# A change to a kernel

A Trainium2 kernel in raw Bass. Each change is traced through the code before it is run; then its result is given, and at the end why.

## The inputs

From the reference program:

~~~python
kernel_name = 'mk_conv_preact_d1_conv_nchw128_225164'
_drawn_inputs = setup_inputs
def setup_inputs(seed: int = 0):
    np.random.seed(seed)
    _w = jnp.asarray
    def _rec_inputs():
        import jax
        import jax.numpy as jnp
        _gk = jax.random.key(seed)
        x = -0.0002091 + 1 * jax.random.normal(jax.random.fold_in(_gk, 1), (64, 128, 56, 56), jnp.float32)
        return x
    x = _rec_inputs()
    def _L0_conv_setup():
        import jax, jax.numpy as jnp
        import numpy as np
        BN_EPS = 1e-05
        def binary_activation(x):
            out_fwd = jnp.sign(x)
            m1 = (x < -1.0).astype(x.dtype)
            m2 = (x < 0.0).astype(x.dtype)
            m3 = (x < 1.0).astype(x.dtype)
            out1 = -1.0 * m1 + (x * x + 2.0 * x) * (1.0 - m1)
            out2 = out1 * m2 + (-x * x + 2.0 * x) * (1.0 - m2)
            out3 = out2 * m3 + 1.0 * (1.0 - m3)
            return jax.lax.stop_gradient(out_fwd - out3) + out3
        def binary_conv3x3(x, w, stride=1):
            scale = jax.lax.stop_gradient(jnp.mean(jnp.abs(w), axis=(1, 2, 3), keepdims=True))
            bw_no_grad = jax.lax.stop_gradient(scale * jnp.sign(w))
            cw = jnp.clip(w, -1.0, 1.0)
            bw = bw_no_grad - jax.lax.stop_gradient(cw) + cw
            return jax.lax.conv_general_dilated(x, bw, window_strides=(stride, stride), padding=[(1, 1), (1, 1)], dimension_numbers=('NCHW', 'OIHW', 'NCHW'))
        def batchnorm_inference(y, gamma, beta, mean, var):
            inv = gamma * jax.lax.rsqrt(var + BN_EPS)
            return y * inv[None, :, None, None] + (beta - mean * inv)[None, :, None, None]
        key = jax.random.key(seed)
        k1, k2, k3 = jax.random.split(key, 3)
        N, Cin, Cout, H, W = (64, 128, 128, 56, 56)
        x = jax.random.normal(k1, (N, Cin, H, W), dtype=jnp.float32)
        weight = jax.random.normal(k2, (Cout, Cin, 3, 3), dtype=jnp.float32) * 0.1
        gamma = jnp.ones((Cout,), dtype=jnp.float32)
        beta = jnp.zeros((Cout,), dtype=jnp.float32)
        bn_mean = jnp.zeros((Cout,), dtype=jnp.float32)
        bn_var = jax.random.uniform(k3, (Cout,), dtype=jnp.float32)
        return {'x': x, 'weight': weight, 'gamma': gamma, 'beta': beta, 'bn_mean': bn_mean, 'bn_var': bn_var}
    _L0_conv_all = _L0_conv_setup()
    _L0_conv_in = {k: v for k, v in _L0_conv_all.items() if k in ('weight', 'gamma', 'beta', 'bn_mean', 'bn_var', )}
    del _L0_conv_all
    return {
        "x": x,
        "L0_conv_weight": _L0_conv_in["weight"],
        "L0_conv_gamma": _L0_conv_in["gamma"],
        "L0_conv_beta": _L0_conv_in["beta"],
        "L0_conv_bn_mean": _L0_conv_in["bn_mean"],
        "L0_conv_bn_var": _L0_conv_in["bn_var"],
    }
def setup_inputs(seed=0):
    import zlib
    import numpy as np
    out = dict(_drawn_inputs(seed))
    spreads = {'L0_conv_gamma': (1.0, 0.2), 'L0_conv_beta': (0.0, 0.513), 'L0_conv_bn_mean': (0.0, 0.328)}
    factors = {}
    for name, (base, spread) in spreads.items():
        noise = np.random.default_rng([zlib.crc32(name.encode()), seed]).standard_normal(out[name].shape)
        drawn = base * np.exp(spread * noise) if base else spread * noise
        out[name] = jnp.asarray(drawn.astype(out[name].dtype))
    for name, factor in factors.items():
        out[name] = (out[name] * factor).astype(out[name].dtype)
    return out
~~~

## The kernel

This version passes the check below.

~~~python
from contextlib import ExitStack
import concourse.bass as bass
from concourse import mybir
F32 = mybir.dt.float32
F32R = mybir.dt.float32r
BF16 = mybir.dt.bfloat16
FP16 = mybir.dt.float16
FP8 = mybir.dt.float8e4
ALU = mybir.AluOpType
ACT = mybir.ActivationFunctionType
AX_X = mybir.AxisListType.X
GN_EPS = 1e-5
BN_EPS = 1e-5
GROUPS = 32
B = 3072.0
def gn_binary_conv_kernel(nc: bass.Bass, x: bass.AP, weight: bass.AP, gamma: bass.AP, beta: bass.AP,
                          bn_mean: bass.AP, bn_var: bass.AP, out: bass.AP):
    N, C, H, W = x.shape
    O, _, KH, KW = weight.shape
    assert C == 128 and O == 128 and KH == 3 and KW == 3 and H % 8 == 0 and N % 2 == 0
    CG = C // GROUPS
    HW = H * W
    TAPS = KH * KW
    TERMS = C * TAPS
    assert 2 * TERMS < B and TERMS * (B + 1) < 2 ** 24
    UNIT = 2.0 ** -20
    TICK = 2.0 ** -24
    assert TERMS < 2048 and B * UNIT / TICK < 65504
    P = N // 2
    NB = 6
    ROWS = 8
    CHUNK = ROWS * W
    CHUNKS = H // ROWS
    GR = [(0, 4), (4, 7)]
    G = len(GR)
    PKR = [(0, 28), (28, 56)]
    PKN = len(PKR)
    PIECE = 448
    DPIECES = HW // PIECE
    TUP = 2 * DPIECES
    JP = 2
    JN = HW // JP
    WP = W + 2
    TURNS = 4
    assert CHUNKS == 7 and CHUNK <= 512 and DPIECES * PIECE == HW and JP * JN == HW
    x_v = x.rearrange("n c h w -> n c (h w)")
    out_v = out.rearrange("n c h w -> n c (h w)")
    w_v = weight.rearrange("o c kh kw -> o (c kh kw)")
    taps = [(ky, kx) for ky in range(KH) for kx in range(KW)]
    def there(n):
        return 0 <= n < P
    with ExitStack() as ctx:
        def sb(name, shape, dt=F32):
            return ctx.enter_context(nc.sbuf_tensor(name, shape, dt))
        def psum(name, shape, dt=F32):
            return ctx.enter_context(nc.psum_tensor(name, shape, dt))
        def sem(name):
            return ctx.enter_context(nc.semaphore(name))
        xt = [sb(f"xt{i}", [C, 2, HW]) for i in range(NB)]
        s = sb("s", [C, 2, H, W], FP8)
        pk = [sb(f"pk{i}", [C, H + 2, WP], F32R) for i in range(2)]
        bot = sb("bot", [O, HW], FP16)
        junk = sb("junk", [C, HW], FP8)
        tuples = [sb(f"tuples{i}", [C, TUP, 3]) for i in range(2)]
        chan = [sb(f"chan{i}", [C, 2, 3]) for i in range(2)]
        spread = sb("spread", [C, 2, CG, 3])
        group = [sb(f"group{i}", [C, 2, 2]) for i in range(2)]
        vare = sb("vare", [C, 2])
        rstd = sb("rstd", [C, 2])
        xscale = sb("xscale", [C, 2])
        mr = sb("mr", [C, 2])
        xbias = sb("xbias", [C, 2])
        ident = sb("ident", [C, C], BF16)
        negb = sb("negb", [C, C], FP16)
        same = sb("same", [C, GROUPS, CG])
        place = sb("place", [C, CG])
        halfneg = sb("halfneg", [C, 2])
        gneps = sb("gneps", [C, 2])
        one = sb("one", [C, 2])
        wraw = xt[NB - 1][:, 1, 0:C * TAPS]
        wsign = xt[NB - 1][:, 1, C * TAPS:C * TAPS * 3 // 2].bitcast(BF16).rearrange("o (c t) -> o c t", t=TAPS)
        wT = sb("wT", [C, TAPS, O], F32R)
        wsum = sb("wsum", [O, 1])
        bn = sb("bn", [O, 4])
        bnvare = sb("bnvare", [O, 1])
        bnr = sb("bnr", [O, 1])
        inv = sb("inv", [O, 1])
        minv = sb("minv", [O, 1])
        obias = sb("obias", [O, 2])
        wmean = sb("wmean", [O, 2])
        oscale = [sb(f"oscale{i}", [O, 1]) for i in range(2)]
        conv = psum("conv", [O, CHUNKS, 512])
        small = psum("small", [C, 512])
        x_loaded = [[sem(f"x_loaded{i}_{h}") for h in range(2)] for i in range(NB)]
        stored = [[sem(f"stored{i}_{h}") for h in range(2)] for i in range(NB)]
        w_loaded = sem("w_loaded")
        bn_loaded = sem("bn_loaded")
        pool_step = sem("pool_step")
        ident_ready = sem("ident_ready")
        same_ready = sem("same_ready")
        bn_ready = sem("bn_ready")
        w_signed = sem("w_signed")
        w_turned = sem("w_turned")
        w_ready = sem("w_ready")
        const_ready = sem("const_ready")
        place_ready = sem("place_ready")
        wmean_ready = sem("wmean_ready")
        oscale_ready = sem("oscale_ready")
        act_mean = sem("act_mean")
        act_square = sem("act_square")
        pieces_done = sem("pieces_done")
        chan_ready = sem("chan_ready")
        spread_ready = sem("spread_ready")
        summed = sem("summed")
        group_ready = sem("group_ready")
        vare_ready = sem("vare_ready")
        rstd_ready = sem("rstd_ready")
        mr_ready = sem("mr_ready")
        affine_ready = sem("affine_ready")
        signed = sem("signed")
        scaled = sem("scaled")
        packed = sem("packed")
        sums_done = sem("sums_done")
        bot_ready = sem("bot_ready")
        top_ready = sem("top_ready")
        top_done = sem("top_done")
        bot_done = sem("bot_done")
        block = ctx.enter_context(nc.Block())
        @block.sync
        def _(sp):
            def weights():
                sp.dma_start(wraw, w_v).then_inc(w_loaded, 16)
                for i, vec in enumerate((gamma, beta, bn_mean, bn_var)):
                    sp.dma_start(bn[:, i:i + 1], vec.rearrange("(c a) -> c a", a=1)).then_inc(bn_loaded, 16)
            def load(n, h):
                b = n % NB
                if n >= NB:
                    sp.wait_ge(stored[b][h], 16 * G * (n // NB))
                elif n == NB - 1 and h == 1:
                    sp.wait_ge(w_signed, 2)
                    sp.wait_ge(w_turned, 1)
                sp.dma_start(xt[b][:, h, :], x_v[2 * n + h]).then_inc(x_loaded[b][h], 16)
            def store_first(n, g):
                lo, hi = GR[g][0] * CHUNK, GR[g][1] * CHUNK
                sp.wait_ge(top_done, G * n + g + 1)
                sp.dma_start(out_v[2 * n, :, lo:hi], xt[n % NB][:, 0, lo:hi]).then_inc(stored[n % NB][0], 16)
            def store_second(n, g):
                lo, hi = GR[g][0] * CHUNK, GR[g][1] * CHUNK
                sp.wait_ge(bot_done, G * n + g + 1)
                sp.dma_start(out_v[2 * n + 1, :, lo:hi], xt[n % NB][:, 1, lo:hi]).then_inc(stored[n % NB][1], 16)
            load(0, 0)
            load(0, 1)
            weights()
            for n in range(1, NB):
                load(n, 0)
                load(n, 1)
            for n in range(0, P + 2, 2):
                for m in (n, n + 1):
                    if there(m - 1):
                        store_first(m - 1, 1)
                        store_second(m - 1, 1)
                    if there(m):
                        store_first(m, 0)
                        store_second(m, 0)
                for m in (n + NB - 1, n + NB):
                    if NB <= m < P:
                        load(m, 0)
                        load(m, 1)
            for b in range(NB):
                for h in range(2):
                    sp.wait_ge(stored[b][h], 16 * G * ((P - 1 - b) // NB + 1))
        @block.gpsimd
        def _(pool):
            count = [0]
            def chain(ins):
                count[0] += 1
                ins.then_inc(pool_step, 1)
                pool.wait_ge(pool_step, count[0])
            chain(pool.memset(ident[:, :], 0.0))
            pool.affine_select(out=ident[:, :], in_=ident[:, :], compare_op=ALU.not_equal, fill=1.0, base=0,
                               pattern=[[-1, C]], channel_multiplier=1).then_inc(ident_ready, 1)
            chain(pool.memset(same[:, :, :], 1.0))
            chain(pool.affine_select(out=same[:, :, :], in_=same[:, :, :], compare_op=ALU.is_ge, fill=0.0, base=0,
                                     pattern=[[-CG, GROUPS], [0, CG]], channel_multiplier=1))
            pool.affine_select(out=same[:, :, :], in_=same[:, :, :], compare_op=ALU.is_ge, fill=0.0, base=CG - 1,
                               pattern=[[CG, GROUPS], [0, CG]], channel_multiplier=-1).then_inc(same_ready, 1)
            chain(pool.memset(halfneg[:, :], -0.5))
            chain(pool.memset(gneps[:, :], GN_EPS))
            chain(pool.memset(one[:, :], 1.0))
            pool.wait_ge(bn_loaded, 64)
            chain(pool.tensor_scalar(bnvare[:, :], bn[:, 3:4], BN_EPS, None, ALU.add))
            chain(pool.tensor_tensor(bnr[:, :], bnvare[:, :], halfneg[:, 0:1], ALU.pow))
            chain(pool.tensor_tensor(inv[:, :], bnr[:, :], bn[:, 0:1], ALU.mult))
            chain(pool.tensor_tensor(minv[:, :], inv[:, :], bn[:, 2:3], ALU.mult))
            chain(pool.tensor_tensor(obias[:, 0:1], bn[:, 1:2], minv[:, :], ALU.subtract))
            pool.tensor_tensor(obias[:, 1:2], bn[:, 1:2], minv[:, :], ALU.subtract).then_inc(bn_ready, 1)
            pool.wait_ge(bn_ready, 1)
            def parameters(n):
                pool.wait_ge(group_ready, 2 * (n + 1))
                pool.tensor_tensor(vare[:, :], group[n % 2][:, :, 1], gneps[:, :], ALU.add).then_inc(vare_ready, 1)
                pool.wait_ge(vare_ready, n + 1)
                pool.tensor_tensor(rstd[:, :], vare[:, :], halfneg[:, :], ALU.pow).then_inc(rstd_ready, 1)
                pool.wait_ge(rstd_ready, n + 1)
                pool.tensor_tensor(mr[:, :], group[n % 2][:, :, 0], rstd[:, :], ALU.mult).then_inc(mr_ready, 1)
                pool.tensor_tensor(xscale[:, :], rstd[:, :], one[:, :], ALU.add).then_inc(affine_ready, 1)
                pool.wait_ge(mr_ready, n + 1)
                pool.tensor_tensor(xbias[:, :], obias[:, :], mr[:, :], ALU.subtract).then_inc(affine_ready, 1)
                pool.wait_ge(affine_ready, 2 * (n + 1))
            def scale(n, h):
                pool.wait_ge(signed, 2 * n + h + 1)
                for q in range(JP):
                    part = xt[n % NB][:, h, q * JN:(q + 1) * JN]
                    pool.tensor_scalar(part, part, xscale[:, h:h + 1], xbias[:, h:h + 1], ALU.mult, ALU.add)\
                        .then_inc(scaled, 1)
            def spread_out(n):
                if n >= 1:
                    pool.wait_ge(summed, n)
                pool.wait_ge(act_square, n + 1)
                pool.wait_ge(chan_ready, n + 1)
                pool.tensor_tensor(spread[:, :, :, :], chan[n % 2][:, :, :].unsqueeze(2).to_broadcast([C, 2, CG, 3]),
                                   place[:, :].unsqueeze(1).unsqueeze(3).to_broadcast([C, 2, CG, 3]), ALU.mult)\
                    .then_inc(spread_ready, 1)
            pool.wait_ge(place_ready, 1)
            spread_out(0)
            for n in range(P):
                parameters(n)
                scale(n, 0)
                if there(n + 1):
                    spread_out(n + 1)
                scale(n, 1)
        @block.scalar
        def _(act):
            def weights():
                act.wait_ge(w_loaded, 16)
                act.activation(wsign.rearrange("o c t -> o (c t)"), wraw, ACT.Sign).then_inc(w_signed, 1)
                act.activation(wraw, wraw, ACT.Abs, accum_out=wsum[:, :]).then_inc(w_signed, 1)
            def mean(n):
                b = n % NB
                if n >= 2:
                    act.wait_ge(spread_ready, n - 1)
                if n >= 1:
                    act.wait_ge(act_square, n)
                act.wait_ge(x_loaded[b][0], 16 * (n // NB + 1))
                act.activation(junk[:, :], xt[b][:, 0, :], ACT.Copy, saturate=False, scale=1.0 / HW,
                               accum_out=chan[n % 2][:, 0, 1:2]).then_inc(act_mean, 1)
            def squares(n):
                act.wait_ge(act_mean, n + 1)
                act.activation(junk[:, :], xt[n % NB][:, 0, :], ACT.Square, saturate=False, scale=-1.0,
                               bias=chan[n % 2][:, 0, 1:2], accum_out=chan[n % 2][:, 0, 2:3]).then_inc(act_square, 1)
            def sign(n, h):
                act.wait_ge(group_ready, 2 * n + h + 1)
                if n >= 1:
                    act.wait_ge(packed, PKN * n)
                act.activation(s[:, h, :, :].rearrange("c h w -> c (h w)"), xt[n % NB][:, h, :], ACT.Sign, saturate=False, scale=-1.0,
                               bias=group[n % 2][:, h, 0:1]).then_inc(signed, 1)
            def second(n, g):
                lo, hi = GR[g]
                act.wait_ge(sums_done, G * n + g + 1)
                if n >= 1:
                    act.wait_ge(bot_done, G * (n - 1) + g + 1)
                    act.wait_ge(top_ready, G * (n - 1) + g + 1)
                act.activation(bot[:, lo * CHUNK:hi * CHUNK].rearrange("o (q m) -> o q m", q=hi - lo),
                               conv[:, lo:hi, 0:CHUNK], ACT.Copy, scale=TICK / (B * UNIT)).then_inc(bot_ready, 1)
            act.wait_ge(const_ready, 1)
            for n in range(-3, P):
                if there(n):
                    second(n, 0)
                if there(n + 2):
                    squares(n + 2)
                if there(n + 3):
                    mean(n + 3)
                if n == -3:
                    weights()
                if there(n):
                    second(n, 1)
                if there(n + 2):
                    sign(n + 2, 0)
                    sign(n + 2, 1)
        @block.tensor
        def _(pe):
            pe.wait_ge(ident_ready, 1)
            pe.wait_ge(w_signed, 1)
            for t in range(TAPS):
                turned = conv[:, t // TURNS, :].bitcast(BF16)[:, (t % TURNS) * O:(t % TURNS + 1) * O]
                last = pe.transpose(turned, wsign[:, :, t], ident[:, :])
            last.then_inc(w_turned, 1)
            pe.wait_ge(same_ready, 1)
            pe.wait_ge(const_ready, 2)
            def sum_group(n):
                pe.wait_ge(spread_ready, n + 1)
                if n >= 1:
                    pe.wait_ge(group_ready, 2 * n)
                pe.matmul(small[:, 0:2 * CG * 3], same[:, :, :].rearrange("c g k -> c (g k)"),
                          spread[:, :, :, :].rearrange("c i k j -> c (i k j)"), start=True, stop=True)\
                    .then_inc(summed, 1)
            def sums(n, c):
                g = [lo <= c < hi for lo, hi in GR].index(True)
                need = [hi >= min(H, ROWS * (c + 1) + 1) for lo, hi in PKR].index(True) + 1
                pe.wait_ge(packed, PKN * n + need)
                if n >= 1:
                    pe.wait_ge(top_done, G * (n - 1) + g + 1)
                for t in range(TAPS):
                    ky, kx = taps[t]
                    last = pe.matmul(conv[:, c, 0:CHUNK], wT[:, t, :],
                                     pk[n % 2][:, c * ROWS + ky:(c + 1) * ROWS + ky, kx:kx + W],
                                     start=(t == 0), stop=(t == TAPS - 1))
                if c + 1 == GR[g][1]:
                    last.then_inc(sums_done, 1)
            def take_out(n, g):
                pe.wait_ge(bot_ready, G * n + g + 1)
                for c in range(*GR[g]):
                    last = pe.matmul(conv[:, c, 0:CHUNK], negb[:, :], bot[:, c * CHUNK:(c + 1) * CHUNK],
                                     start=False, stop=True, skip_group_check=True)
                last.then_inc(top_ready, 1)
            for n in range(-2, P + 1):
                if n == 0:
                    pe.wait_ge(w_ready, 1)
                if there(n):
                    sums(n, 0)
                    sums(n, 1)
                if there(n - 1):
                    take_out(n - 1, 1)
                if there(n):
                    sums(n, 2)
                    sums(n, 3)
                    sums(n, 4)
                    sums(n, 5)
                    take_out(n, 0)
                    sums(n, 6)
                if there(n + 2):
                    sum_group(n + 2)
        @block.vector
        def _(dve):
            for b in range(2):
                dve.memset(pk[b][:, 0:1, :].bitcast(F32), 0.0)
                dve.memset(pk[b][:, H + 1:H + 2, :].bitcast(F32), 0.0)
                dve.memset(pk[b][:, 1:H + 1, 0:1].bitcast(F32), 0.0)
                dve.memset(pk[b][:, 1:H + 1, WP - 1:WP].bitcast(F32), 0.0)
                dve.memset(chan[b][:, 0, 0:1], float(HW))
                last = dve.memset(chan[b][:, 1, 0:1], 1.0)
            last.then_inc(const_ready, 1)
            dve.wait_ge(ident_ready, 1)
            dve.tensor_scalar(negb[:, :], ident[:, :], -B * UNIT / TICK, None, ALU.mult).then_inc(const_ready, 1)
            dve.tensor_reduce(place[:, :], ident[:, :].rearrange("c (g k) -> c k g", k=CG), AX_X, ALU.add)\
                .then_inc(place_ready, 1)
            dve.wait_ge(place_ready, 1)
            def weights():
                dve.wait_ge(w_turned, 1)
                for t in range(0, TAPS, TURNS):
                    m = min(TURNS, TAPS - t)
                    last = dve.tensor_scalar(wT[:, t:t + m, :].rearrange("c t o -> c (t o)"),
                                             conv[:, t // TURNS, :].bitcast(BF16)[:, 0:m * O], UNIT, None, ALU.mult)
                last.then_inc(w_ready, 1)
                dve.wait_ge(w_signed, 2)
                for i, step in enumerate((UNIT, TICK)):
                    last = dve.tensor_scalar(wmean[:, i:i + 1], wsum[:, :], -1.0 / (TERMS * step), None, ALU.mult)
                last.then_inc(wmean_ready, 1)
                dve.wait_ge(wmean_ready, 1)
                dve.wait_ge(bn_ready, 1)
                for i in range(2):
                    last = dve.tensor_tensor(oscale[i][:, :], wmean[:, i:i + 1], inv[:, :], ALU.mult)
                last.then_inc(oscale_ready, 1)
                dve.wait_ge(oscale_ready, 1)
            def pieces(n):
                b = n % NB
                dve.wait_ge(x_loaded[b][1], 16 * (n // NB + 1))
                for i in range(DPIECES):
                    last = dve.bn_stats(tuples[n % 2][:, 2 * i:2 * i + 2, :].rearrange("c k j -> c (k j)"),
                                        xt[b][:, 1, i * PIECE:(i + 1) * PIECE])
                last.then_inc(pieces_done, 1)
            def channel_tuples(n):
                dve.wait_ge(pieces_done, n + 1)
                dve.bn_aggr(chan[n % 2][:, 1, 1:3], tuples[n % 2][:, :, :].rearrange("c k j -> c (k j)"))\
                    .then_inc(chan_ready, 1)
            def group_mean(n):
                if n >= 2:
                    dve.wait_ge(signed, 2 * (n - 1))
                    dve.wait_ge(affine_ready, 2 * (n - 1))
                dve.wait_ge(summed, n + 1)
                for h in range(2):
                    dve.bn_aggr(group[n % 2][:, h, :], small[:, h * CG * 3:(h + 1) * CG * 3]).then_inc(group_ready, 1)
            def pack(n, p):
                dve.wait_ge(signed, 2 * (n + 1))
                if n >= 2:
                    dve.wait_ge(sums_done, G * (n - 1))
                lo, hi = PKR[p]
                dve.scalar_tensor_tensor(out=pk[n % 2][:, 1 + lo:1 + hi, 1:1 + W], in0=s[:, 1, lo:hi, :], scalar=B,
                                         in1=s[:, 0, lo:hi, :], op0=ALU.mult, op1=ALU.add).then_inc(packed, 1)
            def finish_first(n, g):
                lo, hi = GR[g]
                dve.wait_ge(scaled, 2 * JP * n + JP)
                dve.wait_ge(top_ready, G * n + g + 1)
                part = xt[n % NB][:, 0, lo * CHUNK:hi * CHUNK].rearrange("o (q m) -> o q m", q=hi - lo)
                dve.scalar_tensor_tensor(out=part, in0=conv[:, lo:hi, 0:CHUNK], scalar=oscale[0][:, 0:1], in1=part,
                                         op0=ALU.mult, op1=ALU.add).then_inc(top_done, 1)
            def finish_second(n, g):
                lo, hi = GR[g][0] * CHUNK, GR[g][1] * CHUNK
                dve.wait_ge(scaled, 2 * JP * (n + 1))
                dve.wait_ge(bot_ready, G * n + g + 1)
                part = xt[n % NB][:, 1, lo:hi]
                dve.scalar_tensor_tensor(out=part, in0=bot[:, lo:hi], scalar=oscale[1][:, 0:1], in1=part,
                                         op0=ALU.mult, op1=ALU.add).then_inc(bot_done, 1)
            for n in range(-2, P + 1):
                if there(n + 2):
                    pieces(n + 2)
                if there(n - 1):
                    finish_first(n - 1, 1)
                    finish_second(n - 1, 1)
                if there(n + 2):
                    channel_tuples(n + 2)
                if there(n + 1):
                    pack(n + 1, 0)
                if there(n + 1):
                    pack(n + 1, 1)
                if there(n):
                    finish_first(n, 0)
                    finish_second(n, 0)
                if there(n + 2):
                    group_mean(n + 2)
                if n == -2:
                    weights()
_INS = ['x', 'L0_conv_weight', 'L0_conv_gamma', 'L0_conv_beta', 'L0_conv_bn_mean', 'L0_conv_bn_var']
_OUTS = [((64, 128, 56, 56), 'float32')]
def kernel(**inputs):
    import numpy as _np
    import concourse.bacc as _bacc
    from concourse import mybir as _mybir
    from concourse.bass_utils import run_bass_kernel_spmd as _run
    nc = _bacc.Bacc("TRN2", target_bir_lowering=False, num_devices=1)
    arrays, args = {}, []
    for name in _INS:
        a = _np.ascontiguousarray(inputs[name])
        arrays[f"in_{name}_dram"] = a
        args.append(nc.dram_tensor(f"in_{name}_dram", a.shape, _mybir.dt.from_np(a.dtype), kind="ExternalInput").ap())
    for i, (shape, dtype) in enumerate(_OUTS):
        dt = _mybir.dt.from_np(_np.dtype(dtype))
        args.append(nc.dram_tensor(f"out_{i}_dram", shape, dt, kind="ExternalOutput").ap())
    gn_binary_conv_kernel(nc, *args)
    r = _run(nc, [arrays], core_ids=[0])
    got = tuple(r.results[0][f"out_{i}_dram"] for i in range(len(_OUTS)))
    return got[0]
~~~

## The check

Each version is built for the chip and then run in the instruction-level simulator with its race detector on. The run must end, and the outputs must be finite and agree with the reference within bounds. A version can fail by a data race, a semaphore race, a deadlock, NaN or inf, wrong values, a read of memory that it has not written, or a refusal by the build. The simulator fills memory that was never written with NaN and refuses most reads of bytes that still belong to an earlier tile. The race detector takes semaphore waits and drains, with what follows from them, as order. Queue order serves between TensorE's matmuls and transposes, except in the row-tile case below; on another engine it does not order a compute instruction's write after an earlier compute instruction's read, whatever the distance. It also counts as data races, when nothing orders them, two engines on one PSUM bank and 32-partition quadrant, reads included; two matmuls from different row tiles of one tiling mode into one bank and quadrant; and two Pool instructions in which different Q7 cores both read or both write the same 16 partitions, the cores being counted from each operand's start partition. A wait on an engine's compute instruction covers its earlier compute instructions. Most reads of SBUF or PSUM bytes last written under another tensor's name are refused, padding included.

## Change 1, to the kernel above

~~~diff
--- before.py
+++ after.py
@@ -130,8 +130,6 @@
         def _(sp):
             def weights():
                 sp.dma_start(wraw, w_v).then_inc(w_loaded, 16)
-                for i, vec in enumerate((gamma, beta, bn_mean, bn_var)):
-                    sp.dma_start(bn[:, i:i + 1], vec.rearrange("(c a) -> c a", a=1)).then_inc(bn_loaded, 16)
             def load(n, h):
                 b = n % NB
                 if n >= NB:
@@ -148,24 +146,20 @@
                 lo, hi = GR[g][0] * CHUNK, GR[g][1] * CHUNK
                 sp.wait_ge(bot_done, G * n + g + 1)
                 sp.dma_start(out_v[2 * n + 1, :, lo:hi], xt[n % NB][:, 1, lo:hi]).then_inc(stored[n % NB][1], 16)
-            load(0, 0)
-            load(0, 1)
             weights()
-            for n in range(1, NB):
+            for n in range(NB):
                 load(n, 0)
                 load(n, 1)
-            for n in range(0, P + 2, 2):
-                for m in (n, n + 1):
-                    if there(m - 1):
-                        store_first(m - 1, 1)
-                        store_second(m - 1, 1)
-                    if there(m):
-                        store_first(m, 0)
-                        store_second(m, 0)
-                for m in (n + NB - 1, n + NB):
-                    if NB <= m < P:
-                        load(m, 0)
-                        load(m, 1)
+            for n in range(P + 1):
+                if there(n - 1):
+                    store_first(n - 1, 1)
+                    store_second(n - 1, 1)
+                if n >= 1 and there(n + NB - 1):
+                    load(n + NB - 1, 0)
+                    load(n + NB - 1, 1)
+                if there(n):
+                    store_first(n, 0)
+                    store_second(n, 0)
             for b in range(NB):
                 for h in range(2):
                     sp.wait_ge(stored[b][h], 16 * G * ((P - 1 - b) // NB + 1))
@@ -222,14 +216,17 @@
                     .then_inc(spread_ready, 1)
             pool.wait_ge(place_ready, 1)
             spread_out(0)
+            spread_out(1)
             for n in range(P):
                 parameters(n)
                 scale(n, 0)
-                if there(n + 1):
-                    spread_out(n + 1)
                 scale(n, 1)
+                if there(n + 2):
+                    spread_out(n + 2)
         @block.scalar
         def _(act):
+            for i, vec in enumerate((gamma, beta, bn_mean, bn_var)):
+                act.dma_start(bn[:, i:i + 1], vec.rearrange("(c a) -> c a", a=1)).then_inc(bn_loaded, 16)
             def weights():
                 act.wait_ge(w_loaded, 16)
                 act.activation(wsign.rearrange("o c t -> o (c t)"), wraw, ACT.Sign).then_inc(w_signed, 1)
@@ -263,19 +260,19 @@
                                conv[:, lo:hi, 0:CHUNK], ACT.Copy, scale=TICK / (B * UNIT)).then_inc(bot_ready, 1)
             act.wait_ge(const_ready, 1)
             for n in range(-3, P):
+                if n == -3:
+                    weights()
                 if there(n):
                     second(n, 0)
                 if there(n + 2):
                     squares(n + 2)
                 if there(n + 3):
                     mean(n + 3)
-                if n == -3:
-                    weights()
                 if there(n):
                     second(n, 1)
                 if there(n + 2):
+                    sign(n + 2, 1)
                     sign(n + 2, 0)
-                    sign(n + 2, 1)
         @block.tensor
         def _(pe):
             pe.wait_ge(ident_ready, 1)
@@ -312,11 +309,14 @@
                     last = pe.matmul(conv[:, c, 0:CHUNK], negb[:, :], bot[:, c * CHUNK:(c + 1) * CHUNK],
                                      start=False, stop=True, skip_group_check=True)
                 last.then_inc(top_ready, 1)
-            for n in range(-2, P + 1):
+            for n in range(-1, P + 1):
                 if n == 0:
                     pe.wait_ge(w_ready, 1)
                 if there(n):
                     sums(n, 0)
+                if there(n + 1):
+                    sum_group(n + 1)
+                if there(n):
                     sums(n, 1)
                 if there(n - 1):
                     take_out(n - 1, 1)
@@ -324,11 +324,9 @@
                     sums(n, 2)
                     sums(n, 3)
                     sums(n, 4)
+                    take_out(n, 0)
                     sums(n, 5)
-                    take_out(n, 0)
                     sums(n, 6)
-                if there(n + 2):
-                    sum_group(n + 2)
         @block.vector
         def _(dve):
             for b in range(2):
@@ -401,24 +399,23 @@
                 dve.scalar_tensor_tensor(out=part, in0=bot[:, lo:hi], scalar=oscale[1][:, 0:1], in1=part,
                                          op0=ALU.mult, op1=ALU.add).then_inc(bot_done, 1)
             for n in range(-2, P + 1):
+                if n == -2:
+                    weights()
+                if there(n + 1):
+                    group_mean(n + 1)
                 if there(n + 2):
                     pieces(n + 2)
+                    channel_tuples(n + 2)
                 if there(n - 1):
                     finish_first(n - 1, 1)
                     finish_second(n - 1, 1)
-                if there(n + 2):
-                    channel_tuples(n + 2)
                 if there(n + 1):
                     pack(n + 1, 0)
+                if there(n):
+                    finish_first(n, 0)
+                    finish_second(n, 0)
                 if there(n + 1):
                     pack(n + 1, 1)
-                if there(n):
-                    finish_first(n, 0)
-                    finish_second(n, 0)
-                if there(n + 2):
-                    group_mean(n + 2)
-                if n == -2:
-                    weights()
 _INS = ['x', 'L0_conv_weight', 'L0_conv_gamma', 'L0_conv_beta', 'L0_conv_bn_mean', 'L0_conv_bn_var']
 _OUTS = [((64, 128, 56, 56), 'float32')]
 def kernel(**inputs):
~~~

### Trace

1. Hunks in order.
 - SP `weights()`: the four `bn` DMAs leave SP.
 - SP body: weights first, then all loads; stores and loads become one loop over `n` (`xt`, `stored`, `x_loaded`).
 - Pool: `spread_out(1)` is hoisted before the loop, and `spread_out(n + 2)` follows `scale(n, 1)` (`spread`, `summed`, `act_square`, `chan_ready`).
 - ACT: issues the `bn` DMAs; `weights()` moves ahead; `sign(n + 2, 1)` now precedes `sign(n + 2, 0)` (`s`, `signed`).
 - PE: the loop starts at -1, `sum_group(n + 1)` follows `sums(n, 0)`, and `take_out(n, 0)` precedes `sums(n, 5)` (`small`, `conv`).
 - DVE: `weights()` comes first, `group_mean(n + 1)` opens the trip, `channel_tuples` follows `pieces`, and `pack(n + 1, 1)` goes last.

2. The `bn` DMAs. Four DMAs on the ACT queue add 16 each to `bn_loaded`; Pool waits for 64, the complete total, so no partial count is taken for all four. Columns of `bn` are written before `bnvare` reads them. Closed.

3. SP loop, P = 32, NB = 6. Trip 0 stores (0,0). Trip 1 stores (0,1), then `load(6, h)` waits `stored[0][h]` for 16*2*1 = 32, which both stores of image 0 supply. Trip 26 loads image 31, and trip 32 stores (31,1). The final wait for slot 1 is 16*2*(30//6+1) = 192, from images 1, 7, 13, 19, 25, 31. `load(5, 1)` still waits `w_signed` 2 and `w_turned` 1 before overwriting the weight scratch. Counts agree.

4. Startup: can the hoisted `spread_out(1)` deadlock? It waits `summed` 1, `act_square` 2 and `chan_ready` 2.
 - `sum_group(0)` is PE trip -1 and needs only `spread_out(0)`, which needs `squares(0)` (ACT trip -2) and `channel_tuples(0)` (DVE trip -2, after `weights()`).
 - DVE `weights()` needs `w_turned`, `w_signed` 2 and `bn_ready`, all from earlier work.
 - `squares(1)` is ACT trip -1, after `sign(0, *)`, which needs `group_ready` 2 from DVE trip -1.
 - `channel_tuples(1)` is also DVE trip -1, after `group_mean(0)`.
 No cycle here.

5. Trip 0. PE `sums(0, 0)` needs `packed` 1 from DVE trip -1, and `sum_group(1)` then needs `spread_ready` 2. DVE `group_mean(1)` gives `group_ready` 4 to `sign(1, *)` in ACT trip -1. `pack(1, 0)` waits `signed` 4, then `finish_first(0, 0)` needs `take_out(0, 0)`, which needs `second(0, 0)` after `sums(0, 3)`. `pack(1, 1)` follows; `sign(2, *)` needs `packed` 4 and `group_ready` 6, the latter from DVE trip 1 after PE trip 1's `sum_group(2)`. That needs only `packed` 3, `top_done` 1 and `spread_ready` 3. Every edge points backward. A middle trip has the same shape, and in trip 32 only the second groups remain.

6. Reused buffers on DVE. Does `channel_tuples(n)` overwrite `chan[n % 2]` while Pool reads it? `group_mean(n - 1)` precedes it and waits `summed` n, so `spread_out(n - 1)`, and thus `spread_out(n - 2)`, is complete. The same chain passes through `chan_ready` n, covering the earlier `bn_aggr` read of `tuples[n % 2]`. For `group[n % 2]`, the waits `signed` 2(n-1) and `affine_ready` 2(n-1) remain. Those close.

7. PE order and PSUM. `take_out(n, 0)` adds into banks 0 to 3 and `sums(n, 5)` starts in bank 5, so its start clears other bits only; the Trainium skill limits a start's clearing to the output's own 2 KiB bank on the quadrants written. ACT's reads of banks 0 to 3 finish before `bot_ready`. `small` is rewritten only after `group_ready` 2n. No conflict.

8. Sign order. The increments of `signed` carry no half number: each sign adds 1. `scale(n, h)` does `pool.wait_ge(signed, 2 * n + h + 1)`. With h = 0 this is 2n+1, which `sign(n, 1)` now supplies. Yet `scale(n, 0)` writes `xt[n % NB][:, 0, ...]`, which `sign(n, 0)` reads. Does some other wait order them?

9. n = 0: before `scale(0, 0)`, Pool ran `spread_out(1)`, waiting `act_square` 2. `squares(1)` is ACT trip -1 and `sign(0, 0)` is ACT trip -2, earlier on that engine, so the wait covers it. n = 15: `spread_out(16)` at the end of Pool trip 14 waits `act_square` 17; `squares(16)` is ACT trip 14 and `sign(15, 0)` is ACT trip 13, so this is covered too. The same holds through n = 30, where `spread_out(31)` waits `act_square` 32, from `squares(31)` in ACT trip 29; `sign(30, 0)` is trip 28.

10. n = 31: `there(32)` is false, so no `spread_out(32)` exists. Pool's last `act_square` wait is 32, and ACT trip 29 issues `squares(31)`, `second(29, 1)`, `sign(31, 1)`, `sign(31, 0)`: the reads come after it. `parameters(31)` waits `group_ready` 64, from DVE `group_mean(31)` at the start of DVE trip 30, whose waits are `signed` 60, `affine_ready` 60 and `summed` 32. None follows `sign(31, 0)`, which itself waits for `group_ready` 64. Pool's own vare, rstd, mr and affine waits concern Pool alone. `signed` 63 is reached when `sign(31, 1)` ends, with `sign(31, 0)` still to read `xt[1][:, 0, :]`. Pool then writes its first half of 1568 columns with nothing between them.

11. Remaining Pool places: `xscale` and `xbias` are rewritten after self-waits on `rstd_ready` and `mr_ready`, which cover the earlier `scale`; `scale(n, 1)` waits for both signs, 2n+2. `spread` waits `summed`. These are ordered.

12. Weighing: one fault was found, and it does not depend on luck in timing for a detector that goes by order: the write of `scale(31, 0)` against the read of `sign(31, 0)` in `xt[1]`. Everything before image 31 is ordered by the `act_square` wait, and no deadlock appears on the way. The forecast is a data race on the last image.

Verdict before the run: it fails with a data race (chance of passing: 4 in 100).

### Result

The version failed with a data race.

~~~text
RaceCondition: Single-core race (core 0)
WRITE(xt1) without proper synchronization with prior op READ(xt1) which is Activation instruction #194, but this WRITE is only synchronized with Activation instructions through #193.
Prior Instruction I-1734 : ACT Activation wait:S[packed]>=62 out=[dt.float8e4@s_set:[[6272, 128], [1, 3136]]] in=[dt.float32@xt1_set:[[6272, 128], [1, 3136]], dt.float32@group1_set:[[4, 128], [1, 1]], -1, 0] func=ActivationFunctionType.Sign  update:S[signed]++1
Current Instruction I-1105 :  PL TensorScalarPtr wait:S[signed]>=63 out=[dt.float32@xt1_set:[[6272, 128], [1, 1568]]] in=[dt.float32@xt1_set:[[6272, 128], [1, 1568]], dt.float32@xscale_set:[[2, 128], [1, 1]], dt.float32@xbias_set:[[2, 128], [1, 1]]] op0=AluOpType.mult reverse0=False op1=AluOpType.add reverse1=False apply_transpose=False is_tensor_scalar_addr=False is_scalar_tensor_tensor=False is_tensor_tensor_scan=False negate_second_output=False  update:S[scaled]++1
~~~

## Trying a fix

Step 10 found this fault. Activation #194 is `sign(31, 0)`, reading `xt1`; #193 is `sign(31, 1)`, which supplies `signed` 63, the count awaited by the TensorScalarPtr of `scale(31, 0)`. The repair makes that half's first write wait for 64, while keeping the new sign order.

~~~diff
--- before.py
+++ after.py
@@ -202,5 +202,5 @@
                 pool.wait_ge(affine_ready, 2 * (n + 1))
             def scale(n, h):
-                pool.wait_ge(signed, 2 * n + h + 1)
+                pool.wait_ge(signed, 2 * (n + 1))
                 for q in range(JP):
                     part = xt[n % NB][:, h, q * JN:(q + 1) * JN]
~~~

`scale(n, 0)` now waits for both signs of image n, so at image 31 it waits for `signed` 64 and follows the read. The new risk is a deadlock, but `sign(n, 0)` directly follows `sign(n, 1)` on ACT and needs only `group_ready` and `packed` counts that are due before `scale(n, 0)`. The `scaled` counts and their order stay as they were. A second fault hidden behind this one is possible, though none shows in the code. Chance of passing: 93 in 100.

The patched version passed the check.

The run confirms that no race remains for the detector and that the longer wait brings no deadlock; the patched version was not run on a chip. It cures the fault and keeps the new sign order. It gives up letting `scale(31, 0)` start between the two signs of image 31, which is unsafe in this order. Another place to mend is the order of the two sign calls.

## Why change 1 failed

The semaphore `signed` counts signs without naming the half, so a wait value stands for whichever instruction supplies that increment. Before the change `sign(n, 0)` came first, and 2n+1 meant that half 0 had been read. The rule comes from the counting wait itself: `pool.wait_ge` orders Pool after the increments counted, not after a later one. A chip is exposed too: ACT and Pool run independent streams.

The trace in hindsight. Steps 8 to 10 decided it, and step 10 named the exact pair. Two details are false. Step 10 says that `sign(31, 0)` "itself waits for `group_ready` 64": its own wait is 2*31+0+1 = 63, and it is `sign(31, 1)`, issued before it, that waits 64. Step 5 says that `sum_group(2)` needs "only `packed` 3, `top_done` 1 and `spread_ready` 3": it also waits `group_ready` 4, which `group_mean(1)` in DVE trip 0 supplies. Neither changes the verdict. The patched version keeps the rest of the change, so its pass settles for the simulator the deadlock doubt of steps 4 and 5 and the reuse doubts of steps 6, 7 and 11.

To carry over. When two instructions that increment one counting semaphore swap places, check which of them each wait value now stands for, and test the last trip separately, where a wait made for the next item no longer exists to cover the gap.
